# Attention row scaling for first-sweep items moved from the Vector engine to the Scalar engine, with a new reciprocal semaphore

A Trainium2 kernel in raw Bass, reviewed for correctness before it was run.

## The reference

~~~python
import numpy as np
import jax
import jax.numpy as jnp
def _softmax(x, axis=-1):
    return jax.nn.softmax(x, axis=axis)
def _gelu(x):
    return jax.nn.gelu(x, approximate=True)
def _silu(x):
    return jax.nn.silu(x)
def _sigmoid(x):
    return jax.nn.sigmoid(x)
def _layernorm(x, axis=-1, eps=1e-5):
    m = jnp.mean(x, axis=axis, keepdims=True)
    v = jnp.var(x, axis=axis, keepdims=True)
    return (x - m) / jnp.sqrt(v + eps)
def _scatter_add(tgt, idx, src, axis=0):
    return tgt.at[idx].add(src)
def _segment_sum(src, seg, n):
    return jax.ops.segment_sum(src, seg, n)
kernel_name = 'mk_adj_preln_d2_adj_256_b3ee7e'
def setup_inputs(seed: int = 0):
    np.random.seed(seed)
    _w = jnp.asarray
    def _rec_inputs():
        import jax
        import jax.numpy as jnp
        _gk = jax.random.key(seed)
        x = -0.0005146 + 1 * jax.random.normal(jax.random.fold_in(_gk, 1), (8, 2048, 256), jnp.float32)
        _a = jax.random.bernoulli(jax.random.fold_in(_gk, 2), 0.015625, (8, 2048, 2048))
        _a = jnp.logical_or(_a, jnp.swapaxes(_a, -1, -2))
        _a = jnp.logical_or(_a, jnp.eye(2048, dtype=bool))
        adj = _a.astype(jnp.int32)
        return x, adj
    x, adj = _rec_inputs()
    def _L0_gnn_setup():
        import jax, jax.numpy as jnp
        import numpy as np
        B, N, C, OUT, S = (4, 2048, 256, 256, 25)
        DENSITY = 0.008
        key = jax.random.key(seed)
        kA, kX, kW = jax.random.split(key, 3)
        A = jax.random.bernoulli(kA, DENSITY, (B, N, N)).astype(jnp.int32)
        X = jax.random.normal(kX, (B, N, C), dtype=jnp.float32)
        W = jax.random.normal(kW, (2 * C, OUT), dtype=jnp.float32) * np.float32(1.0 / np.sqrt(2 * C))
        b = jnp.zeros((OUT,), dtype=jnp.float32)
        return {'A': A, 'X': X, 'W': W, 'b': b}
    _L0_gnn_all = _L0_gnn_setup()
    _L0_gnn_in = {k: v for k, v in _L0_gnn_all.items() if k in ('W', 'b', )}
    del _L0_gnn_all
    def _L1_gnn_setup():
        import jax, jax.numpy as jnp
        import numpy as np
        B, N, F_IN, F_OUT = (8, 2048, 256, 256)
        key = jax.random.key(seed)
        k1, k2, k3, k4 = jax.random.split(key, 4)
        inp = jax.random.normal(k1, (B, N, F_IN), dtype=jnp.float32)
        adj = jax.random.randint(k2, (B, N, N), 0, 2, dtype=jnp.int32)
        W = jax.random.normal(k3, (F_IN, F_OUT), dtype=jnp.float32) * (1.414 * (6.0 / (F_IN + F_OUT)) ** 0.5)
        a = jax.random.normal(k4, (2 * F_OUT, 1), dtype=jnp.float32) * (1.414 * (6.0 / (2 * F_OUT + 1)) ** 0.5)
        return {'inp': inp, 'adj': adj, 'W': W, 'a': a}
    _L1_gnn_all = _L1_gnn_setup()
    _L1_gnn_in = {k: v for k, v in _L1_gnn_all.items() if k in ('W', 'a', )}
    del _L1_gnn_all
    return {
        "x": x,
        "adj": adj,
        "L0_gnn_W": _L0_gnn_in["W"],
        "L0_gnn_b": _L0_gnn_in["b"],
        "L1_gnn_W": _L1_gnn_in["W"],
        "L1_gnn_a": _L1_gnn_in["a"],
    }
def reference(x, adj, L0_gnn_W, L0_gnn_b, L1_gnn_W, L1_gnn_a):
    import jax
    import jax.numpy as jnp
    def _L0_gnn_ref(A, X, W, b):
        import jax, jax.numpy as jnp
        import numpy as np
        B, N, C, OUT, S = (4, 2048, 256, 256, 25)
        DENSITY = 0.008
        mask = A != 0
        neg_inf = jnp.float32(-jnp.inf)
        pri = -jnp.arange(N, dtype=jnp.float32)
        scores = jnp.where(mask, pri, neg_inf)
        vals, idx = jax.lax.top_k(scores, S)
        valid = vals > neg_inf
        feats = jax.vmap(lambda x, i: x[i])(X, idx)
        feats = jnp.where(valid[..., None], feats, neg_inf)
        agg = feats.max(axis=2)
        degree = mask.sum(axis=-1)
        agg = jnp.where((degree <= S)[..., None], jnp.maximum(agg, 0.0), agg)
        h = jnp.concatenate([X, agg], axis=-1)
        out = jax.nn.relu(jnp.einsum('bnf,fo->bno', h, W) + b)
        return out
    def _L1_gnn_ref(inp, adj, W, a):
        import jax, jax.numpy as jnp
        import numpy as np
        B, N, F_IN, F_OUT = (8, 2048, 256, 256)
        h = jnp.einsum('bnf,fo->bno', inp, W)
        a1 = a[:F_OUT, 0]
        a2 = a[F_OUT:, 0]
        s1 = h @ a1
        s2 = h @ a2
        e = jax.nn.leaky_relu(s1[:, :, None] + s2[:, None, :], negative_slope=0.4)
        att = jnp.where(adj > 0, e, jnp.float32(-1e+20))
        att = jax.nn.softmax(att, axis=1)
        h_prime = jnp.einsum('bij,bjo->bio', att, h)
        return jax.nn.gelu(h_prime, approximate=False)
    h = jnp.maximum(_layernorm(x, axis=-1), 0.0)
    x = x + _L0_gnn_ref(adj, h, L0_gnn_W, L0_gnn_b)
    h = jnp.maximum(_layernorm(x, axis=-1), 0.0)
    x = x + _L1_gnn_ref(h, adj, L1_gnn_W, L1_gnn_a)
    return x
_drawn_inputs = setup_inputs
def setup_inputs(seed=0):
    import zlib
    import numpy as np
    out = dict(_drawn_inputs(seed))
    spreads = {'L0_gnn_b': (0.0, 0.1)}
    factors = {}
    for name, (base, spread) in spreads.items():
        noise = np.random.default_rng([zlib.crc32(name.encode()), seed]).standard_normal(out[name].shape)
        drawn = base * np.exp(spread * noise) if base else spread * noise
        out[name] = jnp.asarray(drawn.astype(out[name].dtype))
    for name, factor in factors.items():
        out[name] = (out[name] * factor).astype(out[name].dtype)
    return out
~~~

## The kernel before

This version passed the check below.

Parts that the change does not touch are left out, as marked.

~~~python
from contextlib import ExitStack
import concourse.bass as bass
from concourse import mybir
fp32 = mybir.dt.float32
bf16 = mybir.dt.bfloat16
i32 = mybir.dt.int32
u8 = mybir.dt.uint8
ALU = mybir.AluOpType
ACT = mybir.ActivationFunctionType
AX = mybir.AxisListType
P = 128
NB, N, C = 8, 2048, 256
TILES = N // P
HALF = N // 2
KEEP = 25
ROWS = N + 1
WORD = 8
WORDS = N // WORD
CHUNKS = (13, 12)
PAIRS = TILES // 2
N_FIRST = 6
EPS = 1e-5
EXP_AND_LN = 6
SLOPE = 0.4
BLOCKED = 1e30
PIECE = 512
C_ID, C_IOTA = 0, P
C_PACK = C_IOTA + WORD
C_ONE = C_PACK + 16
C_KEY = C_ONE + P
C_COLS = C_KEY + WORDS
class Order:
    def __init__(self, sem):
        self.sem, self.n = sem, 0
    def mark(self, instruction):
        instruction.then_inc(self.sem, 1)
        self.n += 1
        return self.n
def graph_layers(nc, x, adj, W0, b0, W1, a1, const_f, const_i, out):
    ctx = ExitStack()
    with ctx:
        def sb(name, shape, dt):
            return ctx.enter_context(nc.sbuf_tensor(name, shape, dt))
        def ps(name, shape, dt):
            return ctx.enter_context(nc.psum_tensor(name, shape, dt))
        def sem(name):
            return ctx.enter_context(nc.semaphore(name))
        table = [nc.dram_tensor(f"h_table{u}", (ROWS, C), fp32).ap() for u in range(2)]
        edges_t = nc.dram_tensor("edges_t", (NB * N, N), u8).ap()
        p_rest = nc.dram_tensor("p_rest", (TILES, P, HALF), fp32).ap()
        x1_dram = nc.dram_tensor("x1_rows", (NB * N, C), fp32).ap()
# ... lines 52 to 83 left out
        hi = sb("hi", [P, KEEP], i32)
        bt = sb("bt", [P, KEEP, WORD], i32)
        cand = sb("cand", [P, KEEP, WORD], fp32)
        cand2 = sb("cand2", [P, KEEP, WORD], fp32)
        top2 = sb("top2", [P, 32], fp32)
        idx = [sb(f"idx{u}", [P, KEEP], i32) for u in range(2)]
        gb = [sb(f"gb{c}", [P, n + (c > 0), C], fp32) for c, n in enumerate(CHUNKS)]
        xl = [sb(f"xl{u}", [P, C], fp32) for u in range(2)]
        hl = [sb(f"hl{u}", [P, 2, C], fp32) for u in range(2)]
        hcat = sb("hcat", [P, 4, P], fp32)
        x1 = [sb(f"x1_{u}", [P, C], fp32) for u in range(2)]
        y1 = sb("y1", [P, C], fp32)
        h1t = sb("h1t", [P, 2, P], fp32)
        h_acc = sb("h_acc", [P, TILES, C + 1], fp32)
        s1_acc = sb("s1_acc", [P, N], fp32)
        h_all = sb("h_all", [P, TILES, C + 1], fp32)
        s1_all = sb("s1_all", [P, N], fp32)
        s2p = sb("s2p", [P, TILES], fp32)
        s2n = sb("s2n", [P, TILES], fp32)
        edge = [sb(f"edge{u}", [P, 2, N], u8) for u in range(2)]
        nbt = sb("nbt", [P, N], bf16)
        val = [sb(f"val{u}", [P, N], fp32) for u in range(2)]
        lk = [sb(f"lk{u}", [P, N], fp32) for u in range(2)]
        hz = [sb(f"hz{u}", [P, C], fp32) for u in range(2)]
        m_t = sb("m_t", [P, 2], fp32)
        m_p = sb("m_p", [P, 2, N // PIECE], fp32)
        m_a = sb("m_a", [P, 2, 2], fp32)
        nb = sb("nb", [P, TILES], fp32)
        za = sb("za", [P, TILES], fp32)
        rz = sb("rz", [P, TILES], fp32)
        xo = sb("xo", [P, 8, C], fp32)
        go = sb("go", [P, 8, C], fp32)
        ps_av = ps("ps_av", [P, 8 * C], fp32)
        ps_n = ps("ps_n", [P, 1024], fp32)
        ps_c = ps("ps_c", [P, 512], fp32)
        ps_l = ps("ps_l", [P, 512], fp32)
        ps_t = ps_l
        sgt = ps_c[:, :].bitcast(bf16)
        words, keyed = ps_c[:, 0:WORDS], ps_c[:, WORDS:2 * WORDS]
        S = {n: sem(n) for n in (
            "consts_in", "weights_in", "bf16_ready", "weights_ready", "ones_ready", "zeros_ready", "zrow_stored",
            "signed", "signs_transposed", "bits_ready", "edges_ready", "edges_stored", "words_done", "words_scaled", "words_read",
            "idx_ready", "stats_ready", "ln_ready", "rs0_ready", "norm_ready", "hn_ready",
            "agg_ready", "cat_transposed", "cat_ready", "out0_done", "y1_ready", "y1_transposed", "h1t_ready",
            "h_done", "h_saved", "h_copied", "s_copied",
            "blocked_ready", "val_ready", "relu_ready", "relu_read", "leaky_ready", "exp_ready", "hz_ready", "av_done",
            "sweep_done", "gelu_done", "xo_in", "res_ready", "out_stored", "order")}
        adj_in = [sem(f"adj_in{u}") for u in range(2)]
        xo_last_in = sem("xo_last_in")
        p_stored = [sem(f"p_stored{u}") for u in range(2)]
        p_in = [sem(f"p_in{u}") for u in range(2)]
        first_in = [sem(f"first_in{m}") for m in range(PAIRS)]
        xn_in = [sem(f"xn_in{u}") for u in range(2)]
        hn_stored = [sem(f"hn_stored{u}") for u in range(2)]
        l_in = [sem(f"l_in{u}") for u in range(2)]
        x1_stored = [sem(f"x1_stored{u}") for u in range(2)]
        edge_in = [sem(f"edge_in{u}") for u in range(2)]
        gathered = [sem(f"gathered{c}") for c in range(len(CHUNKS))]
        maxed = [sem(f"maxed{c}") for c in range(len(CHUNKS))]
        def blocked_of(jj, drain):
            return gb[0][:, 8:12, :].rearrange("p k c -> p (k c)").bitcast(bf16) if drain and jj else nbt
        def lk_of(jj, u, drain):
            return gb[jj][:, 0:8, :].rearrange("p k c -> p (k c)") if drain and u == 0 else lk[jj]
        bn6_first = go[:, 0, 0:6 * TILES].rearrange("p (t s) -> p t s", s=6)
        mv_first = go[:, 1, 0:2 * TILES].rearrange("p (t s) -> p t s", s=2)
        lt_first = go[:, 2, 0:2 * TILES].rearrange("p (s t) -> p s t", s=2)
        ln_first, rs0_first, rs_first, nmr_first = [go[:, 3 + n, 0:TILES] for n in range(4)]
        def firsts(i):
            return i // 32 * 16 + min(i % 32, 16)
        def seconds(i):
            return i // 32 * 16 + max(i % 32 - 16, 0)
        xo_last = ad[0][:, :].bitcast(fp32).rearrange("p (k c) -> p k c", c=C)
        go_last = ad[1][:, :].bitcast(fp32).rearrange("p (k c) -> p k c", c=C)
        def first_rows(m):
            return h_all[:, 2 * m:2 * m + 2, 0:C]
        block = ctx.enter_context(nc.Block())
        @block.sync
        def _(sp):
            def load_adj(a, u):
                sp.dma_start(ad[u][:, :], adj_rows[bass.ds(a * P, P), :]).then_inc(adj_in[u], 16)
            def load_xn(m, dst, loaded):
                sp.dma_start(dst, x_rows[bass.ds(m * 2 * P, 2 * P), :].rearrange("(k p) c -> p k c", p=P)
                             ).then_inc(loaded, 16)
            def store_hn(tb, k, m, u, src):
                sp.wait_ge(S["hn_ready"], m + 1)
                sp.dma_start(table[tb][k * 2 * P:(k + 1) * 2 * P, :].rearrange("(k p) c -> p k c", p=P), src
                             ).then_inc(hn_stored[u], 16)
            def load_l(tb, b, t, u):
                sp.dma_start(xl[u][:, :], x_rows[bass.ds(b * N + t * P, P), :]).then_inc(l_in[u], 16)
                sp.dma_start(hl[u][:, 0, :], table[tb][t * P:(t + 1) * P, :]).then_inc(l_in[u], 16)
            def load_edge(bt_, t, u):
                sp.dma_start(edge[u][:, :, :], edges_t[bass.ds(bt_ * N + (t % 8) * 2 * P, 2 * P), :]
                             .rearrange("(k p) n -> p k n", p=P)).then_inc(edge_in[u], 16)
            sp.dma_start(cf[:, :], const_f[:, 0:C_PACK]).then_inc(S["consts_in"], 16)
# ... lines 178 to 199 left out
            def store_edges(b, q):
# ... lines 201 to 203 left out
                at = 4 * P * (q % 2)
                sp.dma_start(edges_t.rearrange("(b m p) n -> b p m n", p=P, m=TILES)[bass.ds(b, 1)]
                             .rearrange("b p m n -> p (b m) n")[:, :, q * 4 * P:(q + 1) * 4 * P],
                             stage[:, :, at:at + 4 * P]).then_inc(S["edges_stored"], 16)
            store_edges(0, 0)
            def store_p(i, jj):
                sp.wait_ge(S["exp_ready"], firsts(i) + 1)
                sp.wait_ge(p_in[jj], seconds(i) // 2 * 16)
                sp.dma_start(p_rest[i % 32], lk[jj][:, HALF:N]).then_inc(p_stored[jj], 16)
            def load_p(i, jj):
                sp.wait_ge(p_stored[jj], (seconds(i) // 2 + 1) * 16)
                sp.wait_ge(S["av_done"], i)
                sp.dma_start(lk[jj][:, 0:HALF], p_rest[i % 32 - 16]).then_inc(p_in[jj], 16)
            def step(b, tb, t, n, a, l, e, w, last, new, old):
# ... lines 218 to 227 left out
                if e:
# ... lines 229 to 232 left out
                    if w:
                        sp.wait_ge(S["blocked_ready"], (b - 1) * 16 + min(2 * t, 16))
                    load_edge(eb, nt, nt % 2)
                if l and not (b == NB - 1 and t == 15):
                    sp.wait_ge(S["cat_transposed"], v)
                    sp.wait_ge(S["stats_ready"], PAIRS + v)
                    if t == 15:
                        for k in range(2):
                            sp.wait_ge(hn_stored[k], b * 64 + 128)
                        load_l(1 - tb, b + 1, 0, 0)
                    else:
                        load_l(tb, b, t + 1, (t + 1) % 2)
                if old and not before and l:
# ... lines 246 to 251 left out
                if l:
                    sp.wait_ge(S["stats_ready"], PAIRS + v + 1)
                    sp.dma_start(x1_dram[bass.ds(v * P, P), :], x1[u][:, :]).then_inc(x1_stored[u], 16)
                if old and not before and l:
                    store_p(it - 1, 1)
# ... lines 257 to 263 left out
            def load_xo(bt_, h, f):
                sp.wait_ge(S["res_ready"], f)
                for u in range(2):
                    sp.wait_ge(x1_stored[u], bt_ * 128 + 128)
                sp.dma_start(xo[:, :, :], x1_dram[bass.ds(bt_ * N + h * HALF, HALF), :]
                             .rearrange("(k p) c -> p k c", p=P)).then_inc(S["xo_in"], 16)
            def store_out(bt_, h, f):
                sp.wait_ge(S["res_ready"], f + 1)
                sp.dma_start(out_rows[bass.ds(bt_ * N + h * HALF, HALF), :].rearrange("(k p) c -> p k c", p=P),
                             go[:, :, :]).then_inc(S["out_stored"], 16)
            def round_(b, tb, first=False, last=False, drain=False):
                for t in range(TILES // 2 if drain else TILES):
                    step(b, tb, t, n=0 <= t - N_FIRST < PAIRS and not last and not drain, a=not drain and not (last and t >= 10),
                         l=not drain, e=t == 15 or (not first and t < 7),
# ... lines 278 to 304 left out
        def _(pool):
            nc.gpsimd.memset(zeros[:, :], 0.0).then_inc(S["zeros_ready"], 1)
            pool.wait_ge(S["zrow_stored"], 32)
            for b in range(NB):
# ... lines 309 to 311 left out
                for t in range(TILES):
                    g, u, k = b * TILES + t, t % 2, 0
                    pool.wait_ge(S["idx_ready"], g + 1)
                    for c, n in enumerate(CHUNKS):
                        pool.wait_ge(maxed[c], g + 1)
                        for s in range(n):
                            pool.indirect_dma_start(gb[c][:, s + (c > 0), :], None, table[tb],
                                                    bass.IndirectOffsetOnAxis(idx[u][:, k:k + 1], 0)
                                                    ).then_inc(gathered[c], 16)
                            k += 1
        @block.scalar
        def _(act):
# ... lines 324 to 358 left out
                        ins = nc.scalar.activation(row, row, ACT.Relu, bias=nmr_first[:, 2 * m + k:2 * m + k + 1],
                                                   scale=rs_first[:, 2 * m + k:2 * m + k + 1])
                    ins.then_inc(S["hn_ready"], 1)
            def load_tables():
                act.add_instruction(mybir.InstLoadActFuncSet(
                    name=nc.get_next_instruction_name(), engine=mybir.EngineType.Activation,
                    act_func_set_id=EXP_AND_LN, ins=[], outs=[]))
            def first_masks(a):
                sign(a // 2, a, a % 2)
                evacuate_signs(a, a * P, 0)
                evacuate_signs(a, a * P, 1)
                scale_words(a)
            load_tables()
            first_masks(0)
            first_norms()
            for a in range(1, 4):
                first_masks(a)
            def blocked(i, k, jj, u, drain):
                act.wait_ge(edge_in[u], k * 16 + 16)
                act.wait_ge(S["val_ready"], firsts(i) - drain)
                nc.scalar.activation(blocked_of(jj, drain)[:, :], edge[u][:, jj, :], ACT.Identity, scale=BLOCKED, bias=-BLOCKED
                                     ).then_inc(S["blocked_ready"], 1)
            def relu_part(i, j, jj, u, drain):
                act.wait_ge(S["val_ready"], firsts(i) + 1)
                if i < (NB - 1) * 32:
                    relu_half(i, j, jj, 0)
                    return
                act.wait_ge(S["av_done"], i - 2 if drain else i)
                act.wait_ge(p_stored[jj], (NB - 1) * PAIRS * 16)
                nc.scalar.activation(lk_of(jj, u, drain)[:, :], val[jj][:, :], ACT.Relu, scale=1 - SLOPE,
                                     bias=s2p[:, bass.ds(j, 1)]).then_inc(S["relu_ready"], 1)
            def relu_half(i, j, jj, half):
                for p in range(half * HALF, half * HALF + HALF, PIECE):
                    k = firsts(i) * (N // PIECE) + p // PIECE
                    if k >= 2 and k % 4 == 1:
                        act.wait_ge(S["leaky_ready"], k // 4)
                    elif k >= 2:
                        act.wait_ge(S["relu_read"], (k - 2) // 4 * 3 + (k - 2) % 4 + 1)
                    nc.scalar.activation(ps_n[:, k % 2 * PIECE:(k % 2 + 1) * PIECE], val[jj][:, p:p + PIECE], ACT.Relu,
                                         scale=1 - SLOPE, bias=s2p[:, bass.ds(j, 1)]).then_inc(S["relu_ready"], 1)
            def exp_part(i, j, jj, u, drain):
                act.wait_ge(S["leaky_ready"], firsts(i) + 1)
                bias, q = nb[:, bass.ds(j, 1)], lk_of(jj, u, drain)
                nc.scalar.activation(q[:, :], q[:, :], ACT.Exp, bias=bias, accum_out=za[:, bass.ds(j, 1)]
                                     ).then_inc(S["exp_ready"], 1)
            def flush(f):
                act.wait_ge(S["sweep_done"], f + 1)
                act.wait_ge(S["out_stored"], f * 16)
                nc.scalar.activation(go[:, :, :], ps_av[:, :].rearrange("p (k c) -> p k c", c=C), ACT.Gelu
                                     ).then_inc(S["gelu_done"], 1)
                load_tables()
            def flush_last():
                act.wait_ge(S["sweep_done"], 2 * NB)
                for k0, k1, accumulators in ((0, 4, ps_n), (4, 6, ps_c), (6, 8, ps_l)):
                    ins = nc.scalar.activation(go_last[:, k0:k1, :], accumulators[:, :].rearrange("p (k c) -> p k c", c=C),
                                               ACT.Gelu)
                ins.then_inc(S["gelu_done"], 1)
            def step(b, i, u, t, n, a, l, new, old, fl, drain):
                v = b * TILES + i * 2 + u
                k = b * PAIRS + i
                it = (b - 1) * 32 + i * 4 + u * 2
                sweep, before = t // 8 % 2, (t - 1) // 8 % 2
                j = i * 4 + u * 2 - 16 * sweep
                j1 = j - 1 if t % 8 else 15
                j2 = j - 2 if t % 8 else 14
                start, rest = new and not sweep, old and not before
                if start:
                    blocked(it, (b - 1) * 4 + i, 0, u, drain and t > 0)
                if rest and not drain:
                    exp_part(it - 2, j2, 0, 1 - u, drain)
                if rest:
                    relu_part(it - 1, j1, 1, 1 - u, drain and t > 0)
                if rest and drain:
                    exp_part(it - 2, j2, 0, 1 - u, drain)
                if l:
                    act.wait_ge(S["cat_transposed"], v + 1)
                    nc.scalar.copy(hcat[:, :, :], ps_t[:, :].rearrange("p (k n) -> p k n", n=P)).then_inc(S["cat_ready"], 1)
                if rest and it - 1 < (NB - 1) * 32:
                    relu_half(it - 1, j1, 1, 1)
                if fl is not None:
                    flush(fl)
                if start:
                    blocked(it + 1, (b - 1) * 4 + i, 1, u, drain)
                if a:
                    sign(k + 2, v + 4, u)
                if l:
                    root(PAIRS + v, u, slice(0 if n else 2, 3))
                if a:
                    evacuate_signs(v + 4, (v + 4) % 8 * P, 0)
                if l:
                    act.wait_ge(S["norm_ready"], PAIRS + v + 1)
                    nc.scalar.activation(y1[:, :], x1[u][:, :], ACT.Relu, bias=nmr[u][:, 2:3], scale=rs[u][:, 2:3]
                                         ).then_inc(S["y1_ready"], 1)
                if a:
                    evacuate_signs(v + 4, (v + 4) % 8 * P, 1)
                if rest and not (drain and new):
                    exp_part(it - 1, j1, 1, 1 - u, drain)
                if l:
                    act.wait_ge(S["y1_transposed"], v + 1)
                    nc.scalar.copy(h1t[:, :, :], ps_t[:, 0:C].rearrange("p (k n) -> p k n", n=P)
                                   ).then_inc(S["h1t_ready"], 1)
                if start:
                    if not t:
                        act.wait_ge(S["s_copied"], b)
                    relu_part(it, j, 0, u, drain)
                if rest and drain and new:
                    exp_part(it - 1, j1, 1, 1 - u, drain)
                if t == 0 and new:
                    act.wait_ge(S["h_saved"], b * TILES)
                    act.wait_ge(S["hz_ready"], (b - 1) * 32)
                    nc.scalar.copy(h_all[:, :, :], h_acc[:, :, :]).then_inc(S["h_copied"], 1)
                if l:
                    act.wait_ge(S["h_done"], v + 1)
                    if not (b == 0):
                        act.wait_ge(S["s_copied"], b)
                        act.wait_ge(S["h_copied"], b)
                    nc.scalar.copy(h_acc[:, bass.ds(i * 2 + u, 1), :].rearrange("p a c -> p (a c)"), ps_l[:, 0:C + 1])
                    nc.scalar.copy(s1_acc[:, bass.ds((i * 2 + u) * P, P)], ps_l[:, 384:384 + P]).then_inc(S["h_saved"], 1)
                if a:
                    scale_words(v + 4)
                if n:
                    norm_pair(PAIRS + v, u, xn[u])
                if start and not drain:
                    relu_half(it, j, 0, 1)
            def round_(b, first=False, last=False, drain=False):
                def pair(i, t0):
                    for u in range(2):
                        t = t0 + u
                        one = b == 1
                        fl = {1: b * 2 - 3, 9: b * 2 - 2}.get(t) if not first and not (one and t == 1) else None
                        step(b, i, u, t, n=0 <= t - N_FIRST < PAIRS and not last and not drain, a=not drain and not (last and t >= 12),
                             l=not drain, new=not first, old=not first and not (one and t == 0), fl=fl, drain=drain)
                for i in range(PAIRS // 2 if drain else PAIRS):
                    pair(i, 2 * i)
            round_(0, first=True)
            round_(1)
            for b in range(2, NB - 1):
                round_(b)
            round_(NB - 1, last=True)
            round_(NB, drain=True)
            step(NB, PAIRS // 2, 0, PAIRS, n=False, a=False, l=False, new=False, old=True, fl=None, drain=True)
            flush(2 * NB - 2)
            flush_last()
        @block.vector
        def _(dve):
            order = S["order"]
            V = nc.vector
            def end_order(o):
                dve.wait_ge(order, o.n)
                dve.sem_clear(order)
            def first_statistics(o):
                for m in range(PAIRS):
                    dve.wait_ge(first_in[m], 16)
                    for k in range(2):
                        n = o.mark(V.bn_stats(bn6_first[:, 2 * m + k, :], first_rows(m)[:, k, :]))
                dve.wait_ge(order, n)
                for m in range(TILES):
                    ins = V.bn_aggr(mv_first[:, m, :], bn6_first[:, m, :])
                ins.then_inc(S["stats_ready"], PAIRS)
            def first_normaliser(o):
                mean, var = mv_first[:, :, 0], mv_first[:, :, 1]
                dve.wait_ge(S["rs0_ready"], PAIRS)
                n = o.mark(V.tensor_tensor(lt_first[:, 0, :], rs0_first[:, :], rs0_first[:, :], ALU.mult))
                dve.wait_ge(order, n)
                n = o.mark(V.scalar_tensor_tensor(out=lt_first[:, 1, :], in0=var, scalar=EPS, in1=lt_first[:, 0, :],
                                                  op0=ALU.add, op1=ALU.mult))
                dve.wait_ge(order, n)
                n = o.mark(V.tensor_scalar(lt_first[:, 0, :], lt_first[:, 1, :], -0.5, 1.5, ALU.mult, ALU.add))
# ... lines 527 to 549 left out
            def search(o, a, u, find_words, find_nodes):
# ... lines 551 to 573 left out
                for r in range(1, 4):
# ... lines 575 to 577 left out
                    if find_nodes:
                        dve.wait_ge(order, nn)
                        nn = o.mark(V.match_replace(work, top2[:, 8 * r - 8:8 * r], nodes if r == 1 else work, 0.0))
                    if find_words and r < 3:
                        dve.wait_ge(order, nw)
# ... lines 583 to 598 left out
            def chunk_max(o, c, g, u=0):
                dve.wait_ge(gathered[c], (g + 1) * (16 * CHUNKS[c]))
                if c > 0:
                    dve.wait_ge(maxed[c - 1], g + 2)
                dst = gb[1][:, 0, :] if c == 0 else hl[u][:, 1, :]
                if c:
                    dve.wait_ge(S["cat_transposed"], g)
# ... lines 606 to 634 left out
            chunk_max(o, 0, 0)
            end_order(o)
            def item_value(o, i, j, jj, drain):
                off = blocked_of(jj, drain)
                if not (i < 2):
                    dve.wait_ge(S["leaky_ready"], firsts(i) - 1)
                dve.wait_ge(S["blocked_ready"], firsts(i) + 1)
                dve.wait_ge(order, o.n)
                for p in range(0, N, PIECE):
                    q = p // PIECE
                    ins = V.tensor_tensor_reduce(out=val[jj][:, p:p + PIECE], in0=off[:, p:p + PIECE],
                                                 in1=s1_all[:, p:p + PIECE], scale=1.0, scalar=-3e38,
                                                 op0=ALU.add, op1=ALU.max, accum_out=m_p[:, jj, q:q + 1])
                ins.then_inc(S["val_ready"], 1)
            def item_bounds(o, i, j):
                dve.wait_ge(S["val_ready"], firsts(i) + 2)
                dve.wait_ge(order, o.n)
                n = o.mark(V.tensor_reduce(m_t[:, :], m_p[:, :, :], AX.X, ALU.max))
                dve.wait_ge(order, n)
                o.mark(V.tensor_scalar(m_a[:, 1, :], m_t[:, :], -SLOPE, None, ALU.mult))
                n = o.mark(V.scalar_tensor_tensor(out=m_a[:, 0, :], in0=m_t[:, :], scalar=SLOPE - 1,
                                                  in1=s2n[:, bass.ds(j, 2)], op0=ALU.mult, op1=ALU.add))
                dve.wait_ge(order, n)
                o.mark(V.scalar_tensor_tensor(out=nb[:, bass.ds(j, 2)], in0=m_a[:, 0, :], scalar=0.0,
                                              in1=m_a[:, 1, :], op0=ALU.min, op1=ALU.add))
            def item_leaky(o, i, jj, u, drain):
                q = lk_of(jj, u, drain)
                if i >= (NB - 1) * 32:
                    dve.wait_ge(S["relu_ready"], (NB - 1) * TILES * (N // PIECE) + firsts(i) - (NB - 1) * TILES + 1)
                    for p in range(0, N, PIECE):
                        ins = V.scalar_tensor_tensor(out=q[:, p:p + PIECE], in0=val[jj][:, p:p + PIECE], scalar=SLOPE,
                                                     in1=q[:, p:p + PIECE], op0=ALU.mult, op1=ALU.add)
                    ins.then_inc(S["leaky_ready"], 1)
                    return
                dve.wait_ge(S["av_done"], i)
                dve.wait_ge(p_stored[jj], firsts(i) // 2 * 16)
                for p in range(0, N, PIECE):
                    k = firsts(i) * (N // PIECE) + p // PIECE
                    dve.wait_ge(S["relu_ready"], k + 1)
                    ins = V.scalar_tensor_tensor(out=q[:, p:p + PIECE], in0=val[jj][:, p:p + PIECE], scalar=SLOPE,
                                                 in1=ps_n[:, k % 2 * PIECE:(k % 2 + 1) * PIECE], op0=ALU.mult, op1=ALU.add)
                    ins.then_inc(S["relu_read"] if p + PIECE < N else S["leaky_ready"], 1)
            def item_rows(o, i, j, jj, sweep):
                if sweep == 0:
                    dve.wait_ge(S["exp_ready"], firsts(i) + 1)
                    n = o.mark(V.reciprocal(rz[:, bass.ds(j, 1)], za[:, bass.ds(j, 1)]))
                    dve.wait_ge(order, n)
                dve.wait_ge(S["av_done"], i)
                V.tensor_scalar(hz[jj][:, :], h_all[:, bass.ds(j, 1), 0:C].rearrange("p a c -> p (a c)"),
                                rz[:, bass.ds(j, 1)], None, ALU.mult).then_inc(S["hz_ready"], 1)
            def flush(o, f):
                dve.wait_ge(S["gelu_done"], f + 1)
                dve.wait_ge(S["xo_in"], f * 16 + 16)
                dve.wait_ge(order, o.n)
                for k in range(0, 8, PIECE // C):
                    ins = V.tensor_tensor(go[:, k:k + PIECE // C, :], go[:, k:k + PIECE // C, :],
                                          xo[:, k:k + PIECE // C, :], ALU.add)
                ins.then_inc(S["res_ready"], 1)
            def flush_last(o):
                dve.wait_ge(S["gelu_done"], 2 * NB)
                dve.wait_ge(xo_last_in, 16)
                dve.wait_ge(order, o.n)
                V.tensor_tensor(go_last, go_last, xo_last, ALU.add).then_inc(S["res_ready"], 1)
            def take_s1(o, b):
                dve.wait_ge(S["h_saved"], b * TILES)
                if not (b == 1):
                    dve.wait_ge(S["val_ready"], (b - 1) * 16)
                o.mark(V.tensor_copy(s1_all[:, :], s1_acc[:, :]))
            def take_s2(o, b):
                o.mark(V.tensor_scalar(s2p[:, :], h_acc[:, :, C], 1 - SLOPE, None, ALU.mult))
                V.tensor_scalar(s2n[:, :], h_acc[:, :, C], SLOPE - 1, None, ALU.mult).then_inc(S["s_copied"], 1)
            def step(o, b, i, u, t, n, words, nodes, l, g, new, old, fl, drain):
                v = b * TILES + i * 2 + u
                it = (b - 1) * 32 + i * 4 + u * 2
                sweep, before = t // 8 % 2, (t - 1) // 8 % 2
                j = i * 4 + u * 2 - 16 * sweep
                j1 = j - 1 if t % 8 else 15
                j2 = j - 2 if t % 8 else 14
                if l:
                    chunk_max(o, 1, v, u)
                if new:
                    if not t:
                        take_s1(o, b)
                    if not sweep:
                        item_value(o, it, j, 0, drain)
                if old and drain and not before:
                    item_leaky(o, it - 1, 1, 1 - u, drain)
                if old:
                    if t == 1:
                        dve.wait_ge(S["h_copied"], b)
                    item_rows(o, it - 2, j2, 0, before)
                    if not t:
                        item_rows(o, it - 1, j1, 1, before)
                if old and not drain and not before:
                    item_leaky(o, it - 1, 1, 1 - u, drain)
# ... lines 730 to 755 left out
                if l:
                    normaliser(o, PAIRS + v, u, slice(0 if n else 2, 3))
                if g:
                    chunk_max(o, 0, v + 1)
# ... lines 760 to 769 left out
                if old and t:
                    item_rows(o, it - 1, j1, 1, before)
                if new and not drain and not sweep:
                    item_leaky(o, it, 0, u, drain)
            def round_(b, first=False, last=False, drain=False):
                def pair(i, t0):
                    o = Order(order)
                    for u in range(2):
                        t = t0 + u
                        one = b == 1
                        fl = {1: b * 2 - 3, 9: b * 2 - 2}.get(t) if not first and not (one and t == 1) else None
                        step(o, b, i, u, t, n=0 <= t - N_FIRST < PAIRS and not last and not drain,
                             words=not drain and not (last and t >= 13), nodes=not drain and not (last and t >= 14),
                             l=not drain, g=not drain and not (last and t == 15),
                             new=not first, old=not first and not (one and t == 0), fl=fl, drain=drain)
                    end_order(o)
                for i in range(PAIRS // 2 if drain else PAIRS):
                    pair(i, 2 * i)
            round_(0, first=True)
# ... lines 789 to 799 left out
        def _(pe):
            T = nc.tensor
# ... lines 802 to 819 left out
            def av(i, jj, u, drain, whole=False, close=False):
                if i % 32 < 16:
                    pe.wait_ge(S["exp_ready"], firsts(i) + 1)
                else:
                    pe.wait_ge(p_in[jj], (seconds(i) // 2 + 1) * 16)
                pe.wait_ge(S["hz_ready"], i + 1)
                for k in range(TILES if whole else PAIRS):
                    ins = T.matmul(accumulator(k), lk_of(jj, u, drain)[:, k * P:(k + 1) * P], hz[jj][:, :],
                                   start=False, stop=False)
                    if close and k == PAIRS - 1:
                        close_sweep()
                ins.then_inc(S["av_done"], 1)
            def accumulator(k):
                if k < 8:
                    return ps_av[:, k * C:(k + 1) * C]
                if k < 12:
                    return ps_n[:, (k - 8) * C:(k - 7) * C]
                if k < 14:
                    return ps_c[:, (k - 12) * C:(k - 11) * C]
                return ps_l[:, (k - 14) * C:(k - 13) * C]
            def last_banks():
                return ps_n[:, 0:512], ps_n[:, 512:1024], ps_c[:, :], ps_l[:, :]
            def open_last():
                pe.wait_ge(S["words_read"], NB * TILES)
                pe.wait_ge(S["edges_ready"], 2 * NB * TILES)
                pe.wait_ge(S["leaky_ready"], (NB - 1) * TILES)
                pe.wait_ge(S["h_saved"], NB * TILES)
                for bank in last_banks():
# ... lines 848 to 861 left out
            def step(b, i, u, t, a, l, old, drain):
# ... lines 863 to 901 left out
                elif old:
                    av(it - 1, 1, 1 - u, drain)
                    if t % 8 == 0:
                        close_sweep()
            pe.sem_inc(S["av_done"], 1)
            pe.wait_ge(S["bf16_ready"], 1)
            pe.wait_ge(S["ones_ready"], 1)
# ... lines 909 to 915 left out
            def round_(b, first=False, last=False, drain=False):
                def pair(i, t0):
                    for u in range(2):
                        t = t0 + u
                        step(b, i, u, t, a=not drain and not (last and t >= 12), l=not drain,
                             old=not first and not (b == 1 and t == 0), drain=drain)
                for i in range(PAIRS // 2 if drain else PAIRS):
                    pair(i, 2 * i)
            round_(0, first=True)
# ... lines 925 to 930 left out
def constants():
# ... lines 932 to 940 left out
    i[:, :] = 1 << (WORD - 1 - np.arange(WORD))
    return {"const_f": f, "const_i": i}
def kernel(x, adj, L0_gnn_W, L0_gnn_b, L1_gnn_W, L1_gnn_a):
    import numpy as np
# ... lines 945 to 950 left out
    args = [nc.dram_tensor(k, a.shape, mybir.dt.from_np(a.dtype), kind="ExternalInput").ap() for k, a in arrays.items()]
    out = nc.dram_tensor("out_0", (NB, N, C), fp32, kind="ExternalOutput").ap()
    graph_layers(nc, *args, out)
    return run_bass_kernel_spmd(nc, [arrays], core_ids=[0]).results[0]["out_0"]
~~~

## The change

The change takes work off the Vector engine in the attention part of the kernel. For first-sweep items of all graphs but the last, Vector now computes only the reciprocal of the softmax sum and signals `rz_ready`. The Scalar engine then multiplies the `h_all` rows by that reciprocal into `hz` and signals `hz_ready`. Second-sweep items and the draining graph keep the multiplication on Vector, which now waits on `rz_ready` for its own reciprocals.

~~~diff
--- before.py
+++ after.py
@@ -125,9 +125,9 @@
             "signed", "signs_transposed", "bits_ready", "edges_ready", "edges_stored", "words_done", "words_scaled", "words_read",
             "idx_ready", "stats_ready", "ln_ready", "rs0_ready", "norm_ready", "hn_ready",
             "agg_ready", "cat_transposed", "cat_ready", "out0_done", "y1_ready", "y1_transposed", "h1t_ready",
             "h_done", "h_saved", "h_copied", "s_copied",
-            "blocked_ready", "val_ready", "relu_ready", "relu_read", "leaky_ready", "exp_ready", "hz_ready", "av_done",
+            "blocked_ready", "val_ready", "relu_ready", "relu_read", "leaky_ready", "exp_ready", "rz_ready", "hz_ready", "av_done",
             "sweep_done", "gelu_done", "xo_in", "res_ready", "out_stored", "order")}
         adj_in = [sem(f"adj_in{u}") for u in range(2)]
         xo_last_in = sem("xo_last_in")
         p_stored = [sem(f"p_stored{u}") for u in range(2)]
@@ -400,8 +400,13 @@
                 act.wait_ge(S["leaky_ready"], firsts(i) + 1)
                 bias, q = nb[:, bass.ds(j, 1)], lk_of(jj, u, drain)
                 nc.scalar.activation(q[:, :], q[:, :], ACT.Exp, bias=bias, accum_out=za[:, bass.ds(j, 1)]
                                      ).then_inc(S["exp_ready"], 1)
+            def scaled_rows(i, j, jj):
+                act.wait_ge(S["rz_ready"], firsts(i) + 1)
+                act.wait_ge(S["av_done"], i)
+                nc.scalar.mul(hz[jj][:, :], h_all[:, bass.ds(j, 1), 0:C].rearrange("p a c -> p (a c)"), rz[:, bass.ds(j, 1)]
+                              ).then_inc(S["hz_ready"], 1)
             def flush(f):
                 act.wait_ge(S["sweep_done"], f + 1)
                 act.wait_ge(S["out_stored"], f * 16)
                 nc.scalar.activation(go[:, :, :], ps_av[:, :].rearrange("p (k c) -> p k c", c=C), ACT.Gelu
@@ -433,8 +438,9 @@
                 if l:
                     act.wait_ge(S["cat_transposed"], v + 1)
                     nc.scalar.copy(hcat[:, :, :], ps_t[:, :].rearrange("p (k n) -> p k n", n=P)).then_inc(S["cat_ready"], 1)
                 if rest and it - 1 < (NB - 1) * 32:
+                    scaled_rows(it - 2, j2, 0)
                     relu_half(it - 1, j1, 1, 1)
                 if fl is not None:
                     flush(fl)
                 if start:
@@ -477,8 +483,10 @@
                 if a:
                     scale_words(v + 4)
                 if n:
                     norm_pair(PAIRS + v, u, xn[u])
+                if rest and it - 1 < (NB - 1) * 32:
+                    scaled_rows(it - 1, j1, 1)
                 if start and not drain:
                     relu_half(it, j, 0, 1)
             def round_(b, first=False, last=False, drain=False):
                 def pair(i, t0):
@@ -676,10 +684,14 @@
                     ins.then_inc(S["relu_read"] if p + PIECE < N else S["leaky_ready"], 1)
             def item_rows(o, i, j, jj, sweep):
                 if sweep == 0:
                     dve.wait_ge(S["exp_ready"], firsts(i) + 1)
-                    n = o.mark(V.reciprocal(rz[:, bass.ds(j, 1)], za[:, bass.ds(j, 1)]))
-                    dve.wait_ge(order, n)
+                    ins = V.reciprocal(rz[:, bass.ds(j, 1)], za[:, bass.ds(j, 1)]).then_inc(S["rz_ready"], 1)
+                    if i < (NB - 1) * 32:
+                        return
+                    dve.wait_ge(S["rz_ready"], firsts(i) + 1)
+                else:
+                    dve.wait_ge(S["rz_ready"], firsts(i))
                 dve.wait_ge(S["av_done"], i)
                 V.tensor_scalar(hz[jj][:, :], h_all[:, bass.ds(j, 1), 0:C].rearrange("p a c -> p (a c)"),
                                 rz[:, bass.ds(j, 1)], None, ALU.mult).then_inc(S["hz_ready"], 1)
             def flush(o, f):
~~~

## The check

The check is the build for the chip, then a run in the instruction-level simulator with its race detector on. The run must end, and the outputs must be finite and agree with the reference within bounds. The ways it can end:

A. it passes
B. a data race: two accesses to the same memory (SBUF, PSUM or DRAM) that nothing orders, a PSUM bank conflict among them
C. a semaphore race: a wait that different increments can meet, or an increment or clear that is not ordered with a wait and can change what the wait sees
D. deadlock or hang: instructions wait on each other for ever, whether the build finds the cycle, the simulator stops, or the run times out
E. NaN or inf turns up in an output or on the way
F. wrong values: finite, but they differ from the reference by more than the check allows
G. a read of memory that was never written or still holds another tile's data, or an access out of bounds
H. the build refuses the kernel: no space, an operand or instruction that the hardware rules do not allow, or a check of the builder such as low-precision accumulation
I. the chip stops the program with an error

## The review, before the run

**`hz_ready`, least trusted.** Before the change only Vector incremented it, in item order, so `pe.wait_ge(S["hz_ready"], i + 1)` meant that item i was written. Now Scalar increments it for items with i % 32 < 16 and i < 224. Vector increments it for second-sweep items and for the drain. A count names an item only if the two engines are ordered at each hand-over.

*Hand-over 15 to 16 (t = 8 to t = 9, graph 0, `it = 2t`).*
- Scalar issues `scaled_rows(it - 1, j1, 1)`, item 15, almost last in step 8. It comes after the `h_acc` copies, `scale_words` and `norm_pair`.
- Vector's `item_rows(15)` in step 8 is only a reciprocal and returns.
- Early in step 9 Vector runs `chunk_max(o, 1, v, u)` and then `item_rows(16)` with `before = 1`.
- Item 16 waits `rz_ready >= firsts(16) = 16`. Those are Vector's own increments, so the wait says nothing about Scalar.
- Item 16 then waits `av_done >= 16`. `pe.sem_inc(S["av_done"], 1)` starts that count at 1, so 16 means av(0) to av(14) are done. It protects `hz[0]` and does not cover item 15.
- The visible waits in `chunk_max` (`gathered`, `maxed`, `cat_transposed >= v`) all precede Scalar's last operation of step 8.

Nothing shown puts Scalar's item 15 before Vector's item 16. After items 0 to 14 the count is 15. av(15) waits for 16, and either Scalar's item 15 or Vector's item 16 can supply it. In the second case TensorE reads `hz[1]` while it still holds item 13's rows or is being written. `exp_ready` in `av` does not help, because it precedes the scaling. The pattern repeats for graphs 0 to 6. In practice Vector must first finish a chunk maximum, so the usual timing may hide it, but the order is not enforced.

*Hand-over 31 to 32.* Scalar's item 32 waits `rz_ready >= 17`. Vector issues that reciprocal after item 31's `tensor_scalar`, in its strict FIFO, so this one is ordered.

*Hand-over 223 to 224.* Both items are on Vector.

**`rz_ready` counts.** There is one increment per first-sweep item, 16 per graph. Waits of `firsts(i) + 1` for the item itself and `firsts(i)` in the second sweep match. In the drain, `firsts(224) + 1 = 113` follows 112 earlier increments.

**`hz` reuse.** Both engines wait `av_done >= i`, so av(i-2) has released the buffer, provided `hz_ready` is sound.

**`h_all` read on Scalar.** Scalar also writes it. Vector waits `h_copied >= b` at t = 1 before the reciprocal, and Scalar reaches the read through `rz_ready`. Scalar also waits `h_copied` itself under `l`. Safe. Overwriting for the next graph waits `hz_ready >= (b - 1) * 32`, when no later item has started its row scaling.

**`rz` and `za`.** Vector's reads of `rz` are covered by the `rz_ready` waits that replaced the `order` mark. Rewriting a column happens 32 items later. `order` counts stay consistent because the dropped mark also drops its wait.

**Deadlock.** `scaled_rows(it - 2)` needs `exp_part(it - 2)`, earlier on Scalar, and a reciprocal that precedes `item_leaky(it - 1)` on Vector. `scaled_rows(it - 1)` needs `exp_part(it - 1)`, also earlier. `relu_half(it, …, 1)` follows it, and Vector's `item_leaky(it)` follows the reciprocal. No cycle is visible. The remaining risk is the omitted TensorE order: av(it-2) must come after the concatenation transposes, and av(it-1) after the h matmul.

**Trip conditions.** Scalar's guard (`rest`, `it - 1 < 224`) covers t = 1 to 8 of rounds 1 to 7. That matches Vector's early return, with no item skipped or doubled.

**Operands and numerics.** Operands are SBUF fp32 with a per-partition fp32 scale. The ScalarE Activation LUTs page of the Trainium skill allows pointer scales and puts copy in every table set. The multiplication is the same fp32 product.

Chances: A 11%, B 7%, C 72%, D 5%, E 1%, F 2%, G 0.5%, H 1%, I 0.5%.

Forecast: C.

## The result

The version failed with a semaphore race.

~~~text
SemaphoreRace: PE (I-33124) waits for semaphore $139 hz_ready >= 16, which can be met by DVE (I-20587) (incremented it to 16) and also by Activation (I-13412) (incremented it to 17): on hardware the wait may pass after either.
~~~

## The repair

A later version passed the same check. Against the failing version:

~~~diff
--- before.py
+++ after.py
@@ -120,19 +120,19 @@
         ps_t = ps_l
         sgt = ps_c[:, :].bitcast(bf16)
         words, keyed = ps_c[:, 0:WORDS], ps_c[:, WORDS:2 * WORDS]
         S = {n: sem(n) for n in (
             "consts_in", "weights_in", "bf16_ready", "weights_ready", "ones_ready", "zeros_ready", "zrow_stored",
             "signed", "signs_transposed", "bits_ready", "edges_ready", "edges_stored", "words_done", "words_scaled", "words_read",
             "idx_ready", "stats_ready", "ln_ready", "rs0_ready", "norm_ready", "hn_ready",
             "agg_ready", "cat_transposed", "cat_ready", "out0_done", "y1_ready", "y1_transposed", "h1t_ready",
             "h_done", "h_saved", "h_copied", "s_copied",
-            "blocked_ready", "val_ready", "relu_ready", "relu_read", "leaky_ready", "exp_ready", "rz_ready", "hz_ready", "av_done",
+            "blocked_ready", "val_ready", "relu_ready", "relu_read", "leaky_ready", "exp_ready", "rz_ready", "hz_first", "hz_ready", "av_done",
             "sweep_done", "gelu_done", "xo_in", "res_ready", "out_stored", "order")}
         adj_in = [sem(f"adj_in{u}") for u in range(2)]
         xo_last_in = sem("xo_last_in")
         p_stored = [sem(f"p_stored{u}") for u in range(2)]
         p_in = [sem(f"p_in{u}") for u in range(2)]
         first_in = [sem(f"first_in{m}") for m in range(PAIRS)]
         xn_in = [sem(f"xn_in{u}") for u in range(2)]
         hn_stored = [sem(f"hn_stored{u}") for u in range(2)]
         l_in = [sem(f"l_in{u}") for u in range(2)]
@@ -399,19 +399,19 @@
             def exp_part(i, j, jj, u, drain):
                 act.wait_ge(S["leaky_ready"], firsts(i) + 1)
                 bias, q = nb[:, bass.ds(j, 1)], lk_of(jj, u, drain)
                 nc.scalar.activation(q[:, :], q[:, :], ACT.Exp, bias=bias, accum_out=za[:, bass.ds(j, 1)]
                                      ).then_inc(S["exp_ready"], 1)
             def scaled_rows(i, j, jj):
                 act.wait_ge(S["rz_ready"], firsts(i) + 1)
                 act.wait_ge(S["av_done"], i)
                 nc.scalar.mul(hz[jj][:, :], h_all[:, bass.ds(j, 1), 0:C].rearrange("p a c -> p (a c)"), rz[:, bass.ds(j, 1)]
-                              ).then_inc(S["hz_ready"], 1)
+                              ).then_inc(S["hz_first"], 1)
             def flush(f):
                 act.wait_ge(S["sweep_done"], f + 1)
                 act.wait_ge(S["out_stored"], f * 16)
                 nc.scalar.activation(go[:, :, :], ps_av[:, :].rearrange("p (k c) -> p k c", c=C), ACT.Gelu
                                      ).then_inc(S["gelu_done"], 1)
                 load_tables()
             def flush_last():
                 act.wait_ge(S["sweep_done"], 2 * NB)
                 for k0, k1, accumulators in ((0, 4, ps_n), (4, 6, ps_c), (6, 8, ps_l)):
@@ -465,19 +465,20 @@
                                    ).then_inc(S["h1t_ready"], 1)
                 if start:
                     if not t:
                         act.wait_ge(S["s_copied"], b)
                     relu_part(it, j, 0, u, drain)
                 if rest and drain and new:
                     exp_part(it - 1, j1, 1, 1 - u, drain)
                 if t == 0 and new:
                     act.wait_ge(S["h_saved"], b * TILES)
-                    act.wait_ge(S["hz_ready"], (b - 1) * 32)
+                    act.wait_ge(S["hz_first"], (b - 1) * 16)
+                    act.wait_ge(S["hz_ready"], (b - 1) * 16)
                     nc.scalar.copy(h_all[:, :, :], h_acc[:, :, :]).then_inc(S["h_copied"], 1)
                 if l:
                     act.wait_ge(S["h_done"], v + 1)
                     if not (b == 0):
                         act.wait_ge(S["s_copied"], b)
                         act.wait_ge(S["h_copied"], b)
                     nc.scalar.copy(h_acc[:, bass.ds(i * 2 + u, 1), :].rearrange("p a c -> p (a c)"), ps_l[:, 0:C + 1])
                     nc.scalar.copy(s1_acc[:, bass.ds((i * 2 + u) * P, P)], ps_l[:, 384:384 + P]).then_inc(S["h_saved"], 1)
                 if a:
@@ -828,19 +829,24 @@
                 T.matmul(keyed, one_row, key_row, start=True, stop=False)
                 for m in range(TILES):
                     ins = T.matmul(keyed[:, m * 16:(m + 1) * 16], bits[:, m, :], pack, start=False, stop=m == TILES - 1)
                 ins.then_inc(S["words_done"], 1)
             def av(i, jj, u, drain, whole=False, close=False):
                 if i % 32 < 16:
                     pe.wait_ge(S["exp_ready"], firsts(i) + 1)
                 else:
                     pe.wait_ge(p_in[jj], (seconds(i) // 2 + 1) * 16)
-                pe.wait_ge(S["hz_ready"], i + 1)
+                if i % 32 < 16 and i < (NB - 1) * 32:
+                    pe.wait_ge(S["hz_first"], firsts(i) + 1)
+                elif i < (NB - 1) * 32:
+                    pe.wait_ge(S["hz_ready"], seconds(i) + 1)
+                else:
+                    pe.wait_ge(S["hz_ready"], firsts(i) + 1)
                 for k in range(TILES if whole else PAIRS):
                     ins = T.matmul(accumulator(k), lk_of(jj, u, drain)[:, k * P:(k + 1) * P], hz[jj][:, :],
                                    start=False, stop=False)
                     if close and k == PAIRS - 1:
                         close_sweep()
                 ins.then_inc(S["av_done"], 1)
             def accumulator(k):
                 if k < 8:
                     return ps_av[:, k * C:(k + 1) * C]
~~~

## Which parts matter

Each of these was run through the same check:

- only the part of the repair at lines 129 to 129 (from `"blocked_ready", "val_ready", "relu_ready", "relu_read", "leaky_ready"`) of the failing version: failed with a semaphore race, as before
- the repair without its part at lines 408 to 408 (from `).then_inc(S["hz_ready"], 1)`) of the failing version: deadlocked ("DeadlockException: Deadlock detected! / simulate(): machine quiescent with 46 timeline(s) still parked — deadlock: /   core 0 I-12954: parked on SemWait { wait: SyncWait { sync_type: semaphore, id: 108, ant_name: Some("signs_transposed"), wait_mode: sem_ge_imm, wait_value: Some(43), wait_reg: None }, receive_overhead_ns: 8 }")
- the repair without its part at lines 474 to 474 (from `act.wait_ge(S["hz_ready"], (b - 1) * 32)`) of the failing version: deadlocked ("DeadlockException: Deadlock detected! / simulate(): machine quiescent with 8 timeline(s) still parked — deadlock: /   core 0 I-13663: parked on SemWait { wait: SyncWait { sync_type: semaphore, id: 140, ant_name: Some("hz_ready"), wait_mode: sem_ge_imm, wait_value: Some(32), wait_reg: None }, receive_overhead_ns: 8 }")
- the repair without its part at lines 837 to 837 (from `pe.wait_ge(S["hz_ready"], i + 1)`) of the failing version: deadlocked ("DeadlockException: Deadlock detected! / simulate(): machine quiescent with 46 timeline(s) still parked — deadlock: /   core 0 I-12954: parked on SemWait { wait: SyncWait { sync_type: semaphore, id: 108, ant_name: Some("signs_transposed"), wait_mode: sem_ge_imm, wait_value: Some(43), wait_reg: None }, receive_overhead_ns: 8 }")

## Why

**The fault.** In the failing version two engines increment `hz_ready`. Scalar does it in `scaled_rows` for first-sweep items of graphs 0 to 6. Vector does it in `item_rows` for second-sweep items and for the drain. TensorE still reads the count as an item number: `pe.wait_ge(S["hz_ready"], i + 1)`. That holds only if increments arrive in item order, and nothing printed enforces this from item 15 to item 16.

**The arithmetic.** The wait for 16 is `av` with i = 15, in graph 0.
- In round b = 1, `it = 2t`. At t = 8 Scalar issues `scaled_rows(it - 1, j1, 1)`, item 15, near the end of the step. Vector's `item_rows` for item 15 is only the reciprocal and returns.
- At t = 9 Vector runs `item_rows` for item 16. It waits `rz_ready >= firsts(16) = 16`, which are Vector's own increments. It then waits `av_done >= 16`.
- `pe.sem_inc(S["av_done"], 1)` starts that count at 1, so 16 means av(0) to av(14) are done. Neither wait involves Scalar's item 15.
- Items 0 to 14 bring `hz_ready` to 15. The next increment may be Vector's item 16 or Scalar's item 15.

The message fits: DVE raised the count to 16 and Activation to 17. In that run item 16 came before item 15. The wait for item 15 could therefore pass while `hz[1]` still held item 13's rows or was being written.

**The repair.** Scalar now increments `hz_first`, and `hz_ready` has Vector as its only visible source. TensorE waits `firsts(i) + 1` on `hz_first` in the first sweep. In the second sweep it waits `seconds(i) + 1` on `hz_ready`. In the drain it waits `firsts(i) + 1` on `hz_ready`: seven graphs give 7 × 16 = 112 increments, and item 224 waits for 113. Each count again names one item of one engine, so this cures the order and does more than silence the check.

**The parts.** All belong together.
- The declaration alone leaves the race.
- Without the `then_inc` at line 408, nothing visible increments `hz_first`. av(0) waits for `hz_first >= 1` for ever.
- Without line 837, av(0) waits for `hz_ready >= 1`. Vector's first increment is item 16, which waits `av_done >= 16` and so needs av(0) to av(14).
- Those two runs print the same parked wait, on `signs_transposed` for 43. Its code is left out, so how that waiter follows from TensorE's stop is not shown.
- Without line 474, Scalar at b = 2, t = 0 waits `hz_ready >= 32` before copying `h_all`. Vector reaches 16 with item 31 in its own t = 0. Its next increment would be item 48, but `item_leaky` for item 32, at the end of that same step, waits for pieces that Scalar's `relu_half(it, j, 0, 1)` supplies only after the copy, which Scalar has not reached. The printed wait value is 32.

**Not settled.** The hand-over from item 31 to item 32 looks ordered through `rz_ready`, but the tool's message gives one finding only. Nothing printed reports on the same pattern at item 15 of later graphs. Whether an extra wait for item 15 in Vector's item 16 would also pass is not run.

## On a chip

Yes. The Trainium skill, "Trainium Architecture — The Big Picture", says engines run their own streams in parallel and synchronise only through semaphores, so av(15) may read `hz[1]` before Scalar has written item 15's rows and accumulate finite wrong values, and nothing shown would report it. This rests on that page, the code and the message's "on hardware the wait may pass after either"; no run on a chip is shown.

## The review in hindsight

The review was right, and the tool's numbers confirm its derivation. The deciding step was to ask, for each hand-over of `hz_ready` between Scalar and Vector, which wait orders the two. It found that item 16's waits, `rz_ready >= 16` and `av_done >= 16`, say nothing of Scalar's item 15, and it named the wait for 16 in av(15).

One remark went too far: "In practice Vector must first finish a chunk maximum, so the usual timing may hide it". It weighed only Vector's delay, although the review had itself listed operations that stand ahead of Scalar's item 15. In step 8, `scaled_rows` for item 15 stands behind a wait on `h_done`, the `h_acc` copies, `scale_words` and any `norm_pair`. The message shows that Vector's increment came first in the simulated run, so the timing did not hide the fault.

## What to carry to other kernels

When part of a producer's work moves to another engine, list every wait on its completion semaphore. A count names an item only while the increments arrive in item order, so where two engines supply them, check each hand-over for something that enforces that order. A wait on the engine's own increments, or on consumers of earlier items, does not by itself order the other engine's last item. If the semaphore is split, recount every wait on it: leaving one old threshold in place deadlocked this kernel.
